# Adjacency loading moved from the sync queue's staging buffer to casting DMAs on the GpSimd queue, with masks made in place

A Trainium2 kernel in raw Bass, reviewed for correctness before it was run.

## The reference

~~~python
import numpy as np
import jax
import jax.numpy as jnp
def _softmax(x, axis=-1):
    return jax.nn.softmax(x, axis=axis)
def _gelu(x):
    return jax.nn.gelu(x, approximate=True)
def _silu(x):
    return jax.nn.silu(x)
def _sigmoid(x):
    return jax.nn.sigmoid(x)
def _layernorm(x, axis=-1, eps=1e-05):
    m = jnp.mean(x, axis=axis, keepdims=True)
    v = jnp.var(x, axis=axis, keepdims=True)
    return (x - m) / jnp.sqrt(v + eps)
def _scatter_add(tgt, idx, src, axis=0):
    return tgt.at[idx].add(src)
def _segment_sum(src, seg, n):
    return jax.ops.segment_sum(src, seg, n)
kernel_name = 'mk_adj_resnorm_d2_adj_r2_86e014'
def setup_inputs(seed: int=0):
    np.random.seed(seed)
    _w = jnp.asarray
    def _rec_inputs():
        import jax
        import jax.numpy as jnp
        _gk = jax.random.key(seed)
        x = -0.0002928 + 1 * jax.random.normal(jax.random.fold_in(_gk, 1), (16, 512, 256), jnp.float32)
        _a = jax.random.bernoulli(jax.random.fold_in(_gk, 2), 0.00390625, (16, 512, 512))
        _a = jnp.logical_or(_a, jnp.swapaxes(_a, -1, -2))
        _a = jnp.logical_or(_a, jnp.eye(512, dtype=bool))
        adj = _a.astype(jnp.int32)
        return (x, adj)
    x, adj = _rec_inputs()
    def _L0_gnn_setup():
        import jax, jax.numpy as jnp
        import numpy as np
        L = 3
        D = 256
        B, N = (8, 512)
        EPS = 1e-05
        def layernorm(x, gamma, beta):
            mu = jnp.mean(x, axis=-1, keepdims=True)
            var = jnp.var(x, axis=-1, keepdims=True)
            return (x - mu) * jax.lax.rsqrt(var + EPS) * gamma + beta
        key = jax.random.key(seed)
        ks = jax.random.split(key, 12)
        s = 1.0 / np.sqrt(D)
        node_features = jax.random.normal(ks[0], (B, N, D), dtype=jnp.float32)
        adjacency_matrix = jax.random.randint(ks[1], (B, N, N), 0, 2, dtype=jnp.int32)
        return {'node_features': node_features, 'adjacency_matrix': adjacency_matrix, 'attn_w': jax.random.normal(ks[2], (L, 2 * D), dtype=jnp.float32) * (1.0 / np.sqrt(2 * D)), 'attn_b': jax.random.normal(ks[3], (L,), dtype=jnp.float32) * 0.01, 'W1': jax.random.normal(ks[4], (L, D, 4 * D), dtype=jnp.float32) * s, 'b1': jnp.zeros((L, 4 * D), dtype=jnp.float32), 'W2': jax.random.normal(ks[5], (L, 4 * D, D), dtype=jnp.float32) * (1.0 / np.sqrt(4 * D)), 'b2': jnp.zeros((L, D), dtype=jnp.float32), 'g1': jnp.ones((L, D), dtype=jnp.float32), 'beta1': jnp.zeros((L, D), dtype=jnp.float32), 'g2': jnp.ones((L, D), dtype=jnp.float32), 'beta2': jnp.zeros((L, D), dtype=jnp.float32)}
    _L0_gnn_all = _L0_gnn_setup()
    _L0_gnn_in = {k: v for k, v in _L0_gnn_all.items() if k in ('attn_w', 'attn_b', 'W1', 'b1', 'W2', 'b2', 'g1', 'beta1', 'g2', 'beta2')}
    del _L0_gnn_all
    def _L1_gnn_setup():
        import jax, jax.numpy as jnp
        import numpy as np
        ALPHA = 0.2
        K_NUM = 16
        NEG_INF = -9000000000000000.0
        key = jax.random.key(seed)
        k1, k2, k3, k4 = jax.random.split(key, 4)
        B, N, F_in, F_out = (4, 1024, 256, 256)
        h = jax.random.normal(k1, (B, N, F_in), dtype=jnp.float32)
        adj = jax.random.randint(k2, (B, N, N), 0, 2, dtype=jnp.int32)
        def xavier(k, shape, gain=1.414):
            fan_in, fan_out = (shape[0], shape[1])
            bound = gain * np.sqrt(6.0 / (fan_in + fan_out))
            return jax.random.uniform(k, shape, jnp.float32, -bound, bound)
        W = xavier(k3, (F_in, F_out))
        a = xavier(k4, (2 * F_out, 1))
        return {'h': h, 'adj': adj, 'W': W, 'a': a}
    _L1_gnn_all = _L1_gnn_setup()
    _L1_gnn_in = {k: v for k, v in _L1_gnn_all.items() if k in ('W', 'a')}
    del _L1_gnn_all
    return {'x': x, 'adj': adj, 'L0_gnn_attn_w': _L0_gnn_in['attn_w'], 'L0_gnn_attn_b': _L0_gnn_in['attn_b'], 'L0_gnn_W1': _L0_gnn_in['W1'], 'L0_gnn_b1': _L0_gnn_in['b1'], 'L0_gnn_W2': _L0_gnn_in['W2'], 'L0_gnn_b2': _L0_gnn_in['b2'], 'L0_gnn_g1': _L0_gnn_in['g1'], 'L0_gnn_beta1': _L0_gnn_in['beta1'], 'L0_gnn_g2': _L0_gnn_in['g2'], 'L0_gnn_beta2': _L0_gnn_in['beta2'], 'L1_gnn_W': _L1_gnn_in['W'], 'L1_gnn_a': _L1_gnn_in['a']}
def reference(x, adj, L0_gnn_attn_w, L0_gnn_attn_b, L0_gnn_W1, L0_gnn_b1, L0_gnn_W2, L0_gnn_b2, L0_gnn_g1, L0_gnn_beta1, L0_gnn_g2, L0_gnn_beta2, L1_gnn_W, L1_gnn_a):
    import jax
    import jax.numpy as jnp
    def _L0_gnn_ref(node_features, adjacency_matrix, attn_w, attn_b, W1, b1, W2, b2, g1, beta1, g2, beta2):
        import jax, jax.numpy as jnp
        import numpy as np
        L = 3
        D = 256
        B, N = (8, 512)
        EPS = 1e-05
        def layernorm(x, gamma, beta):
            mu = jnp.mean(x, axis=-1, keepdims=True)
            var = jnp.var(x, axis=-1, keepdims=True)
            return (x - mu) * jax.lax.rsqrt(var + EPS) * gamma + beta
        n = adjacency_matrix.shape[-1]
        mask = adjacency_matrix.astype(jnp.float32) + jnp.eye(n, dtype=jnp.float32) > 0
        x = node_features
        d = x.shape[-1]
        for l in range(attn_w.shape[0]):
            si = x @ attn_w[l, :d]
            sj = x @ attn_w[l, d:]
            scores = si[:, :, None] + sj[:, None, :] + attn_b[l]
            scores = jnp.where(scores >= 0, scores, 0.2 * scores)
            scores = jnp.where(mask, scores, -jnp.inf)
            attn = jax.nn.softmax(scores, axis=-1)
            agg = jnp.einsum('bij,bjd->bid', attn, x)
            h = layernorm(x + agg, g1[l], beta1[l])
            ff = jax.nn.gelu(h @ W1[l] + b1[l], approximate=False) @ W2[l] + b2[l]
            x = layernorm(h + ff, g2[l], beta2[l])
        return x
    def _L1_gnn_ref(h, adj, W, a):
        import jax, jax.numpy as jnp
        import numpy as np
        ALPHA = 0.2
        K_NUM = 16
        NEG_INF = -9000000000000000.0
        F_out = W.shape[1]
        Wh = jnp.einsum('bnf,fo->bno', h, W)
        a1, a2 = (a[:F_out, 0], a[F_out:, 0])
        e_src = Wh @ a1
        e_dst = Wh @ a2
        e = e_src[:, :, None] + e_dst[:, None, :]
        e = jnp.where(e > 0, e, ALPHA * e)
        e = jnp.where(adj > 0, e, NEG_INF)
        attention = jax.nn.softmax(e, axis=2)
        topk_vals = jax.lax.top_k(attention, K_NUM)[0]
        kth = topk_vals[:, :, -1:]
        attention = jnp.where(attention < kth, 0.0, attention)
        h_prime = jnp.einsum('bij,bjo->bio', attention, Wh)
        return jax.nn.elu(h_prime)
    x = _layernorm(x + _L0_gnn_ref(x, adj, L0_gnn_attn_w, L0_gnn_attn_b, L0_gnn_W1, L0_gnn_b1, L0_gnn_W2, L0_gnn_b2, L0_gnn_g1, L0_gnn_beta1, L0_gnn_g2, L0_gnn_beta2), axis=-1)
    x = _layernorm(x + _L1_gnn_ref(x, adj, L1_gnn_W, L1_gnn_a), axis=-1)
    return x
_drawn_inputs = setup_inputs
def setup_inputs(seed=0):
    import zlib
    import numpy as np
    out = dict(_drawn_inputs(seed))
    spreads = {'L0_gnn_b1': (0.0, 0.1),
     'L0_gnn_b2': (0.0, 0.1),
     'L0_gnn_g1': (1.0, 0.2),
     'L0_gnn_beta1': (0.0, 0.1),
     'L0_gnn_g2': (1.0, 0.2),
     'L0_gnn_beta2': (0.0, 0.1)}
    factors = {'L0_gnn_attn_b': 64.0}
    for name, (base, spread) in spreads.items():
        noise = np.random.default_rng([zlib.crc32(name.encode()), seed]).standard_normal(out[name].shape)
        drawn = base * np.exp(spread * noise) if base else spread * noise
        out[name] = jnp.asarray(drawn.astype(out[name].dtype))
    for name, factor in factors.items():
        out[name] = (out[name] * factor).astype(out[name].dtype)
    return out
~~~

## The kernel before

This version passed the check below.

~~~python
import concourse.bass as bass
from concourse import mybir
from contextlib import ExitStack
B, N, D, F = 16, 512, 256, 1024
FFN_LAYERS = 3
LAST = FFN_LAYERS
LAYERS = FFN_LAYERS + 1
P = 128
NT = N // P
DT = D // P
FT = F // P
EPS = 1e-5
SLOPE = 0.2
MASKED = 9e15
TOP = 16
STREAMS = LAYERS
ORDER = (2, 1, 0, 3)
ROUNDS = B + LAYERS - 1
SLOTS = ROUNDS * LAYERS
BODY = STREAMS * LAYERS
FIRST_STEP = -3
LOOP_FIRST = (LAYERS - 1) * LAYERS + 1
LOOP_COUNT = (SLOTS - LAYERS * (LAYERS - 1) - 3 - LOOP_FIRST) // BODY
def slot(j):
    if not 0 <= j < SLOTS:
        return None
    layer = ORDER[j % LAYERS]
    b = j // LAYERS - layer
    return (layer, b) if 0 <= b < B else None
def is_ffn(j):
    return slot(j) is not None and slot(j)[0] < FFN_LAYERS
def is_last(j):
    return slot(j) is not None and slot(j)[0] == LAST
def is_skip(j):
    return slot(j) is not None and slot(j)[0] == FFN_LAYERS - 1
def is_first(j):
    return slot(j) is not None and slot(j)[0] == 0
def is_any(j):
    return slot(j) is not None
def before(kind, j):
    return sum(1 for m in range(max(0, min(j, SLOTS))) if kind(m))
class Step:
    def __init__(self, k, turn=None):
        self.k, self.turn = k, turn
    def count(self, kind, j, per, extra=0):
        c = per * before(kind, j) + extra
        if self.turn is None:
            return c
        return self.turn * (per * (before(kind, LOOP_FIRST + BODY) - before(kind, LOOP_FIRST))) + c
    def batch(self, j):
        b = slot(j)[1]
        return b if self.turn is None else self.turn * STREAMS + b
def run_steps(engine, step):
    for k in range(FIRST_STEP, LOOP_FIRST):
        step(Step(k))
    with engine.Fori(0, LOOP_COUNT) as turn:
        for k in range(LOOP_FIRST, LOOP_FIRST + BODY):
            step(Step(k, turn))
    for k in range(LOOP_FIRST + LOOP_COUNT * BODY, SLOTS + 1):
        step(Step(k))
def gnn_kernel(nc, x, adj, attn_w, attn_b, W1, b1, W2, b2, g1, beta1, g2, beta2, W, a, out):
    f32, f32r, bf16, i32 = (mybir.dt.float32, mybir.dt.float32r, mybir.dt.bfloat16, mybir.dt.int32)
    ALU = mybir.AluOpType
    ACT = mybir.ActivationFunctionType
    x_v = x.rearrange("b (t p) d -> b p t d", p=P)
    out_v = out.rearrange("b (t p) d -> b p t d", p=P)
    adj_v = adj.rearrange("b (t p) j -> b t p j", p=P)
    ctx = ExitStack()
    with ctx:
        def sb(name, shape, dt=f32):
            return ctx.enter_context(nc.sbuf_tensor(name, shape, dt))
        def bank(name):
            return ctx.enter_context(nc.psum_tensor(name, [P, 512], f32))
        def sem(name):
            return ctx.enter_context(nc.semaphore(name))
        w1h = sb("w1h", [P, FFN_LAYERS, DT, F], f32r)
        w1l = sb("w1l", [P, FFN_LAYERS, DT, F], f32r)
        w2h = sb("w2h", [P, FFN_LAYERS, FT, D], f32r)
        w2l = sb("w2l", [P, FFN_LAYERS, FT, D], f32r)
        wg = sb("wg", [P, DT, D])
        attn_b_w = sb("attn_b_w", [P, FFN_LAYERS, 2, D])
        a_b = sb("a_b", [P, 2, D])
        b2_b = sb("b2_b", [P, FFN_LAYERS, D])
        g1_b = sb("g1_b", [P, FFN_LAYERS, D])
        beta1_b = sb("beta1_b", [P, FFN_LAYERS, D])
        g2_b = sb("g2_b", [P, FFN_LAYERS, D])
        beta2_b = sb("beta2_b", [P, FFN_LAYERS, D])
        attn_bias = sb("attn_bias", [P, FFN_LAYERS])
        b1_col = sb("b1_col", [P, FFN_LAYERS * FT])
        ident = sb("ident", [P, P])
        minus_half = sb("minus_half", [P, NT])
        waited = sb("waited", [P, NT])
        feat = [sb(f"feat{q}", [P, NT, D]) for q in range(STREAMS)]
        mask = [sb(f"mask{q}", [P, NT, N], bf16) for q in range(STREAMS)]
        adj_in = sb("adj_in", [P, N // 2], i32)
        x_again = sb("x_again", [P, NT, D])
        wh = sb("wh", [P, NT, D])
        prob = [sb(f"prob{i}", [P, NT, N]) for i in range(2)]
        small = sb("small", [P, N])
        relu = sb("relu", [P, N])
        hid = [sb(f"hid{i}", [P, NT, D]) for i in range(2)]
        hTh = sb("hTh", [P, DT, N], f32r)
        hTl = sb("hTl", [P, DT, N], f32r)
        gh = sb("gh", [P, 2, N], f32r)
        gl = sb("gl", [P, 2, N], f32r)
        dot = sb("dot", [P, 2, 2, NT])
        source = sb("source", [P, 2, NT])
        carrier = sb("carrier", [P, NT])
        low = sb("low", [P, 2, NT])
        den = sb("den", [P, 2, NT])
        rden = sb("rden", [P, NT])
        top = sb("top", [P, 2, TOP])
        stats = {n: sb(f"stats_{n}", [P, NT, 6]) for n in ("att", "fin", "ffn", "skip")}
        mom = {n: sb(f"mom_{n}", [P, NT, 2]) for n in ("att", "fin", "ffn", "skip")}
        veps = {n: sb(f"veps_{n}", [P, NT]) for n in ("att", "fin", "ffn", "skip")}
        rstd = {n: sb(f"rstd_{n}", [P, NT]) for n in ("att", "fin", "ffn", "skip")}
        tb = [bank(f"tb{i}") for i in range(2)]
        fb = [bank(f"fb{i}") for i in range(2)]
        yb = [bank(f"yb{i}") for i in range(2)]
        ab = [bank(f"ab{i}") for i in range(2)]
        sj = tb[0]
        consts_loaded = sem("consts_loaded")
        ident_ready = sem("ident_ready")
        weights_in = [sem(f"weights_in{i}") for i in range(2)]
        weights_hi = sem("weights_hi")
        weights_lo = sem("weights_lo")
        x_loaded = sem("x_loaded")
        adj_loaded = sem("adj_loaded")
        diag_loaded = sem("diag_loaded")
        again_loaded = sem("again_loaded")
        stored = sem("stored")
        hT_out = sem("hT_out")
        pT_out = sem("pT_out")
        agg_out = sem("agg_out")
        sj_out = sem("sj_out")
        up_out = sem("up_out")
        down_out = sem("down_out")
        xT_out = sem("xT_out")
        wh_out = sem("wh_out")
        hTh_done = sem("hTh_done")
        pT_copied = sem("pT_copied")
        small_done = sem("small_done")
        relu_done = sem("relu_done")
        exp_done = sem("exp_done")
        gelu_done = sem("gelu_done")
        xT_copied = sem("xT_copied")
        wh_copied = sem("wh_copied")
        elu_exp = sem("elu_exp")
        hTl_done = sem("hTl_done")
        gl_done = sem("gl_done")
        dots_done = sem("dots_done")
        masked_done = sem("masked_done")
        cut_done = sem("cut_done")
        elu_in = sem("elu_in")
        ab_read = sem("ab_read")
        att_var = sem("att_var")
        att_norm = sem("att_norm")
        fin_sum = sem("fin_sum")
        fin_var = sem("fin_var")
        fin_norm = sem("fin_norm")
        ffn_sum = sem("ffn_sum")
        ffn_var = sem("ffn_var")
        ffn_norm = sem("ffn_norm")
        skip_sum = sem("skip_sum")
        skip_var = sem("skip_var")
        skip_norm = sem("skip_norm")
        mask_made = sem("mask_made")
        diag_made = sem("diag_made")
        bias_made = sem("bias_made")
        plus_b2 = sem("plus_b2")
        att_rstd = sem("att_rstd")
        fin_rstd = sem("fin_rstd")
        ffn_rstd = sem("ffn_rstd")
        skip_rstd = sem("skip_rstd")
        def stream(j):
            return slot(j)[1] % STREAMS
        chunks = []
        for l in range(FFN_LAYERS):
            for d in range(DT):
                chunks.append((W1[l].rearrange("(d p) n -> p d n", p=P)[:, d, :],
                               w1h[:, l, d, :], w1l[:, l, d, :]))
            for h in range(2):
                rows = slice(h * FT // 2, (h + 1) * FT // 2)
                chunks.append((W2[l].rearrange("(f p) n -> p f n", p=P)[:, rows, :],
                               w2h[:, l, rows, :].rearrange("p f n -> p (f n)"),
                               w2l[:, l, rows, :].rearrange("p f n -> p (f n)")))
        def staged(c):
            return hid[c % 2][:, :, :].rearrange("p t d -> p (t d)")
        def load_views():
            yield wg[:, :, :], W.rearrange("(d p) n -> p d n", p=P)
            yield attn_b_w[:, :, :, :].rearrange("p l s d -> p (l s d)"), attn_w.rearrange("l d -> (l d)")
            yield a_b[:, :, :].rearrange("p s d -> p (s d)"), a.rearrange("d o -> (d o)")
            for dst, src in ((b2_b, b2), (g1_b, g1), (beta1_b, beta1), (g2_b, g2), (beta2_b, beta2)):
                yield dst[:, :, :].rearrange("p l d -> p (l d)"), src.rearrange("l d -> (l d)")
            yield attn_bias[:, :], attn_b
        N_CONSTS = 10
        block = ctx.enter_context(nc.Block())
        @block.sync
        def _(sp):
            for n, (dst, src) in enumerate(load_views()):
                if n:
                    src = src.partition_broadcast(P)
                sp.dma_start(dst, src).then_inc(consts_loaded, 16)
            with nc.allow_non_contiguous_dma(reason="one small load of a bias, turned"):
                sp.dma_start(b1_col[:, :], b1.rearrange("l (f p) -> p (l f)", p=P)).then_inc(consts_loaded, 16)
            for c, (src, hi, lo) in enumerate(chunks):
                if c >= 2:
                    sp.wait_ge(weights_lo, c - 1)
                dst = staged(c)
                if len(src.shape) == 3:
                    dst = dst.rearrange("p (f n) -> p f n", n=D)
                sp.dma_start(dst, src).then_inc(weights_in[c % 2], 16)
            def step(s):
                k = s.k
                if is_skip(k):
                    if before(is_skip, k):
                        sp.wait_ge(skip_sum, s.count(is_skip, k, 1))
                    sp.dma_start(x_again[:, :, :], x_v[s.batch(k)]).then_inc(again_loaded, 16)
                j = k + 3
                if is_first(j):
                    for u in range(2 * NT):
                        if u == 0 and before(is_last, j):
                            sp.wait_ge(diag_made, s.count(is_last, j, NT))
                        elif u or before(is_first, j):
                            sp.wait_ge(mask_made, s.count(is_first, j, 2 * NT, u))
                        cols = slice(u % 2 * (N // 2), (u % 2 + 1) * (N // 2))
                        sp.dma_start(adj_in[:, :], adj_v[s.batch(j), u // 2][:, cols]).then_inc(adj_loaded, 16)
                    if is_last(k):
                        sp.wait_ge(fin_sum, s.count(is_last, k + 1, 1))
                    sp.dma_start(feat[stream(j)][:, :, :], x_v[s.batch(j)]).then_inc(x_loaded, 16)
                if is_last(j):
                    for t in range(NT):
                        if t == 0 and is_first(j - 1):
                            sp.wait_ge(mask_made, s.count(is_first, j, 2 * NT))
                        else:
                            sp.wait_ge(diag_made, s.count(is_last, j, NT, t))
                        sp.dma_start(adj_in[:, 0:P], adj_v[s.batch(j), t][:, t * P:(t + 1) * P])\
                          .then_inc(diag_loaded, 16)
                if is_last(k - 1):
                    sp.wait_ge(fin_norm, s.count(is_last, k, 1))
                    sp.dma_start(out_v[s.batch(k - 1)], hid[(k - 1) % 2][:, :, :]).then_inc(stored, 16)
            run_steps(sp, step)
            sp.wait_ge(stored, 16 * B)
        @block.gpsimd
        def _(pool):
            g = nc.gpsimd
            g.memset(ident[:, :], 0.0).then_inc(ident_ready, 1)
            g.memset(minus_half[:, :], -0.5).then_inc(ident_ready, 1)
            pool.wait_ge(ident_ready, 2)
            g.affine_select(out=ident[:, :], in_=ident[:, :], compare_op=ALU.not_equal, fill=1.0,
                            base=0, pattern=[[-1, P]], channel_multiplier=1).then_inc(ident_ready, 1)
            pool.wait_ge(ident_ready, 3)
            pool.wait_ge(consts_loaded, 16 * N_CONSTS)
            def power(kind):
                return g.tensor_tensor(rstd[kind][:, :], veps[kind][:, :], minus_half[:, :], ALU.pow)
            def may_wait():
                g.tensor_tensor(waited[:, :], minus_half[:, :], minus_half[:, :], ALU.mult)
                pool.drain()
            def make_mask(s, j, u):
                q, t, h = stream(j), u // 2, u % 2
                pool.wait_ge(adj_loaded, s.count(is_first, j, 16 * 2 * NT, 16 * u + 16))
                may_wait()
                half = mask[q][:, t, h * (N // 2):(h + 1) * (N // 2)]
                made = g.tensor_scalar(half, adj_in[:, :], 0.0, -MASKED, ALU.is_le, ALU.mult)
                if t * P // (N // 2) == h:
                    pool.drain()
                    diag = mask[q][:, t, t * P:(t + 1) * P]
                    made = g.affine_select(out=diag, in_=diag, compare_op=ALU.not_equal, fill=0.0, base=0,
                                           pattern=[[-1, P]], channel_multiplier=1)
                made.then_inc(mask_made, 1)
            def make_diagonal(s, j, t):
                pool.wait_ge(diag_loaded, s.count(is_last, j, 16 * NT, 16 * t + 16))
                may_wait()
                g.tensor_scalar(mask[stream(j)][:, t, t * P:(t + 1) * P], adj_in[:, 0:P], 0.0, -MASKED,
                                ALU.is_le, ALU.mult).then_inc(diag_made, 1)
            def masks(s, j, t):
                if is_first(j):
                    make_mask(s, j, 2 * t)
                    make_mask(s, j, 2 * t + 1)
                if is_last(j):
                    make_diagonal(s, j, t)
            def score_bias(s, j, t):
                if t == 0:
                    pool.wait_ge(small_done, s.count(is_any, j + 1, 1))
                    pool.wait_ge(mask_made, s.count(is_first, j + 1, 2 * NT))
                    if before(is_last, j + 1):
                        pool.wait_ge(diag_made, s.count(is_last, j + 1, NT))
                g.tensor_tensor(prob[j % 2][:, t, :], small[:, :], mask[stream(j)][:, t, :], ALU.add)\
                 .then_inc(bias_made, 1)
            def step(s):
                k = s.k
                if is_ffn(k):
                    l = slot(k)[0]
                    pool.wait_ge(hT_out, s.count(is_ffn, k + 1, DT))
                    h = hid[k % 2][:, :, :]
                    bias = b2_b[:, l:l + 1, :].to_broadcast([P, NT, D])
                    g.tensor_tensor(h, h, bias, ALU.add).then_inc(plus_b2, 1)
                masks(s, k + 3, 0)
                masks(s, k + 3, 1)
                if is_skip(k - 1):
                    pool.wait_ge(skip_var, s.count(is_skip, k, 1))
                    power("skip").then_inc(skip_rstd, 1)
                masks(s, k + 3, 2)
                if is_any(k + 2):
                    score_bias(s, k + 2, 0)
                    score_bias(s, k + 2, 1)
                if is_ffn(k + 1):
                    pool.wait_ge(att_var, s.count(is_ffn, k + 2, 1))
                    power("att").then_inc(att_rstd, 1)
                if is_any(k + 2):
                    score_bias(s, k + 2, 2)
                    score_bias(s, k + 2, 3)
                if is_last(k):
                    pool.wait_ge(fin_var, s.count(is_last, k + 1, 1))
                    power("fin").then_inc(fin_rstd, 1)
                if is_ffn(k):
                    pool.wait_ge(ffn_var, s.count(is_ffn, k + 1, 1))
                    power("ffn").then_inc(ffn_rstd, 1)
                masks(s, k + 3, 3)
            run_steps(pool, step)
        @block.scalar
        def _(act):
            ac = nc.scalar
            for c, (src, hi, lo) in enumerate(chunks):
                act.wait_ge(weights_in[c % 2], 16 * (c // 2 + 1))
                ac.activation(hi, staged(c), ACT.Copy).then_inc(weights_hi, 1)
            act.wait_ge(consts_loaded, 16 * N_CONSTS)
            def exponentials(s, j, t):
                act.wait_ge(masked_done, s.count(is_any, j, NT, t + 1))
                p = prob[j % 2][:, t, :]
                ac.activation(p, p, ACT.Exp, bias=low[:, j % 2, t:t + 1], scale=-1.0,
                              accum_out=den[:, j % 2, t:t + 1]).then_inc(exp_done, 1)
            def copy_pT(s, j, t):
                act.wait_ge(pT_out, s.count(is_any, j, NT, t + 1))
                bank = tb[1] if is_last(j) else tb[t % 2]
                ac.activation(prob[j % 2][:, t, :], bank[:, :], ACT.Copy).then_inc(pT_copied, 1)
            def source_scores(s, j, t):
                if t == 0:
                    act.wait_ge(sj_out, s.count(is_any, j + 1, 1))
                    if before(is_any, j):
                        act.wait_ge(bias_made, s.count(is_any, j, NT))
                    ac.activation(small[:, :], sj[:, :], ACT.Copy, scale=SLOPE).then_inc(small_done, 1)
                if before(is_any, j) or t:
                    act.wait_ge(masked_done, s.count(is_any, j, NT, t))
                ac.activation(relu[:, :], sj[:, :], ACT.Relu, bias=source[:, j % 2, t:t + 1], scale=1.0 - SLOPE)\
                  .then_inc(relu_done, 1)
            def step(s):
                k = s.k
                for t in range(NT):
                    if is_any(k + 1):
                        exponentials(s, k + 1, t)
                    if is_ffn(k) and t in (1, 2):
                        d = t - 1
                        act.wait_ge(hT_out, s.count(is_ffn, k, DT, d + 1))
                        ac.activation(hTh[:, d, :], tb[d][:, :], ACT.Copy).then_inc(hTh_done, 1)
                if is_last(k):
                    act.wait_ge(elu_in, s.count(is_last, k + 1, 1))
                    ac.activation(wh[:, :, :], wh[:, :, :], ACT.Exp).then_inc(elu_exp, 1)
                for f in range(FT):
                    if is_ffn(k):
                        l = slot(k)[0]
                        act.wait_ge(up_out, s.count(is_ffn, k, FT, f + 1))
                        if f >= 2:
                            act.wait_ge(down_out, s.count(is_ffn, k, FT, f - 1))
                        b = b1_col[:, l * FT + f:l * FT + f + 1]
                        ac.activation(gh[:, f % 2, :], fb[f % 2][:, :], ACT.Gelu, bias=b)
                        ac.activation(fb[f % 2][:, :], fb[f % 2][:, :], ACT.Gelu, bias=b).then_inc(gelu_done, 1)
                    if is_last(k + 1):
                        if f == 6:
                            copy_pT(s, k + 1, 0)
                        if f >= 4 and is_any(k + 2):
                            source_scores(s, k + 2, f - 4)
                        if f == 7:
                            for t in range(1, NT):
                                copy_pT(s, k + 1, t)
                    else:
                        if is_any(k + 1) and 2 <= f <= 4:
                            if f == 2:
                                copy_pT(s, k + 1, 0)
                            copy_pT(s, k + 1, f - 1)
                        if f >= 4 and is_any(k + 2):
                            source_scores(s, k + 2, f - 4)
                j = k + 3
                if is_last(j):
                    for d in range(DT):
                        act.wait_ge(xT_out, s.count(is_last, j, DT, d + 1))
                        ac.activation(prob[j % 2][:, d, :], tb[d][:, :], ACT.Copy).then_inc(xT_copied, 1)
                    if before(is_last, j):
                        act.wait_ge(fin_sum, s.count(is_last, j, 1))
                    for h in range(2):
                        act.wait_ge(wh_out, s.count(is_last, j, 2, h + 1))
                        rows = wh[:, 2 * h:2 * h + 2, :].rearrange("p t d -> p (t d)")
                        ac.activation(rows, ab[h][:, :], ACT.Copy).then_inc(wh_copied, 1)
            run_steps(act, step)
        @block.vector
        def _(dve):
            v = nc.vector
            for c, (src, hi, lo) in enumerate(chunks):
                dve.wait_ge(weights_hi, c + 1)
                v.tensor_tensor(lo, staged(c), hi.bitcast(f32), ALU.subtract).then_inc(weights_lo, 1)
            dve.wait_ge(consts_loaded, 16 * N_CONSTS)
            def moments(kind, rows, done):
                dve.drain()
                for t in range(NT):
                    v.bn_aggr(mom[kind][:, t, :], stats[kind][:, t, :])
                dve.drain()
                v.tensor_scalar(veps[kind][:, :], mom[kind][:, :, 1], EPS, None, ALU.add).then_inc(done, 1)
            def variance(kind, rows, done):
                dve.drain()
                for t in range(NT):
                    v.bn_stats(stats[kind][:, t, :], rows[:, t, :])
                moments(kind, rows, done)
            def centre(kind, rows, gamma):
                for t in range(NT):
                    v.scalar_tensor_tensor(out=rows[:, t, :], in0=rows[:, t, :], scalar=mom[kind][:, t, 0:1],
                                           in1=gamma, op0=ALU.subtract, op1=ALU.mult)
                dve.drain()
            def scale(kind, rows, dst, beta, done):
                for t in range(NT):
                    last = v.scalar_tensor_tensor(out=dst[:, t, :], in0=rows[:, t, :], scalar=rstd[kind][:, t:t + 1],
                                                  in1=beta, op0=ALU.mult, op1=ALU.add)
                last.then_inc(done, 1)
            def normalise(kind, rows, done):
                for t in range(NT):
                    last = v.tensor_scalar(rows[:, t, :], rows[:, t, :], mom[kind][:, t, 0:1],
                                           rstd[kind][:, t:t + 1], ALU.subtract, ALU.mult)
                last.then_inc(done, 1)
            def cut(s, j, t):
                p, rest = prob[j % 2][:, t, :], ab[1][:, :]
                dve.wait_ge(exp_done, s.count(is_any, j, NT, t + 1))
                v.tensor_copy(carrier[:, t:t + 1], minus_half[:, t:t + 1])
                v.max(top[:, t % 2, 0:8], p)
                dve.drain()
                v.match_replace(rest, top[:, t % 2, 0:8], p, -1.0)
                dve.drain()
                v.max(top[:, t % 2, 8:16], rest)
                dve.drain()
                v.scalar_tensor_tensor(out=p, in0=p, scalar=top[:, t % 2, TOP - 1:TOP], in1=p,
                                       op0=ALU.is_ge, op1=ALU.mult).then_inc(cut_done, 1)
            def masked_scores(s, j, t):
                dve.wait_ge(relu_done, s.count(is_any, j, NT, t + 1))
                dve.wait_ge(bias_made, s.count(is_any, j, NT, t + 1))
                v.tensor_copy(carrier[:, t:t + 1], minus_half[:, t:t + 1])
                p = prob[j % 2][:, t, :]
                v.tensor_tensor_reduce(out=p, in0=p, in1=relu[:, :], scale=-1.0, scalar=3e38, op0=ALU.add,
                                       op1=ALU.min, accum_out=low[:, j % 2, t:t + 1]).then_inc(masked_done, 1)
            def dots(s, j, n):
                l = slot(j)[0]
                if l == LAST:
                    rows, vec = wh, a_b[:, n, :]
                    dve.wait_ge(wh_copied, s.count(is_last, j + 1, 2))
                else:
                    rows, vec = feat[stream(j)], attn_b_w[:, l, n, :]
                    if l == 0:
                        dve.wait_ge(x_loaded, s.count(is_first, j + 1, 16))
                for t in range(NT):
                    v.tensor_tensor_reduce(out=prob[j % 2][:, 2 * n + t // 2, t % 2 * D:(t % 2 + 1) * D],
                                           in0=rows[:, t, :], in1=vec, scale=1.0, scalar=0.0, op0=ALU.mult,
                                           op1=ALU.add, accum_out=dot[:, j % 2, n, t:t + 1])
                if n == 1:
                    dve.drain()
                    bias = 0.0 if l == LAST else attn_bias[:, l:l + 1]
                    v.tensor_scalar(source[:, j % 2, :], dot[:, j % 2, 0, :], bias, 1.0 - SLOPE,
                                    ALU.add, ALU.mult).then_inc(dots_done, 1)
            def attended(s, j, h):
                q, rows = stream(j), hid[j % 2]
                if h == 0:
                    dve.drain()
                    if is_last(j - 2) or is_last(j) and not is_any(j - 2) and before(is_last, j):
                        dve.wait_ge(stored, s.count(is_last, j, 16))
                    dve.wait_ge(exp_done, s.count(is_any, j + 1, NT))
                    v.reciprocal(rden[:, :], den[:, j % 2, :])
                    dve.drain()
                dve.wait_ge(agg_out, s.count(is_any, j, NT, 2 * h + 2))
                for t in (2 * h, 2 * h + 1):
                    got = ab[h][:, (t % 2) * D:(t % 2 + 1) * D]
                    if is_last(j):
                        last = v.tensor_scalar(rows[:, t, :], got, rden[:, t:t + 1], None, ALU.mult)
                    else:
                        last = v.scalar_tensor_tensor(out=rows[:, t, :], in0=got, scalar=rden[:, t:t + 1],
                                                      in1=feat[q][:, t, :], op0=ALU.mult, op1=ALU.add)
                last.then_inc(ab_read, 1)
                if not is_last(j):
                    dve.drain()
                    for t in (2 * h, 2 * h + 1):
                        v.bn_stats(stats["att"][:, t, :], rows[:, t, :])
            def step(s):
                k = s.k
                if is_ffn(k):
                    for d in range(DT):
                        dve.wait_ge(hTh_done, s.count(is_ffn, k, DT, d + 1))
                        v.tensor_tensor(hTl[:, d, :], tb[d][:, :], hTh[:, d, :].bitcast(f32), ALU.subtract)\
                         .then_inc(hTl_done, 1)
                if is_last(k):
                    attended(s, k, 0)
                    attended(s, k, 1)
                    dve.drain()
                    v.tensor_scalar(wh[:, :, :], hid[k % 2][:, :, :], 0.0, None, ALU.min).then_inc(elu_in, 1)
                if is_ffn(k - 1):
                    l, q, h = slot(k - 1)[0], stream(k - 1), hid[(k - 1) % 2]
                    centre("ffn", h, g2_b[:, l, :])
                    dve.wait_ge(ffn_rstd, s.count(is_ffn, k, 1))
                    scale("ffn", h, feat[q], beta2_b[:, l, :], ffn_norm)
                    dve.drain()
                if is_skip(k - 1):
                    dve.wait_ge(again_loaded, s.count(is_skip, k, 16))
                    v.tensor_tensor(feat[q][:, :, :], feat[q][:, :, :], x_again[:, :, :], ALU.add)\
                     .then_inc(skip_sum, 1)
                    variance("skip", feat[q], skip_var)
                if is_last(k - 1):
                    dve.wait_ge(fin_rstd, s.count(is_last, k, 1))
                    normalise("fin", hid[(k - 1) % 2], fin_norm)
                for f in range(FT):
                    if is_ffn(k):
                        dve.wait_ge(gelu_done, s.count(is_ffn, k, FT, f + 1))
                        v.tensor_tensor(gl[:, f % 2, :], fb[f % 2][:, :], gh[:, f % 2, :].bitcast(f32), ALU.subtract)\
                         .then_inc(gl_done, 1)
                    if f < 2 and is_any(k + 2):
                        dots(s, k + 2, f)
                    if f == 2 and is_skip(k - 1):
                        dve.wait_ge(skip_rstd, s.count(is_skip, k, 1))
                        normalise("skip", feat[q], skip_norm)
                    if is_last(k + 1) and 2 <= f < 6:
                        cut(s, k + 1, f - 2)
                    if is_ffn(k + 1):
                        l1, h1 = slot(k + 1)[0], hid[(k + 1) % 2]
                        if f == 3:
                            attended(s, k + 1, 0)
                        if f == 5:
                            attended(s, k + 1, 1)
                            moments("att", h1, att_var)
                        if f == 6:
                            centre("att", h1, g1_b[:, l1, :])
                        if f == 7:
                            dve.wait_ge(att_rstd, s.count(is_ffn, k + 2, 1))
                            scale("att", h1, h1, beta1_b[:, l1, :], att_norm)
                    if f >= 4 and is_any(k + 2):
                        masked_scores(s, k + 2, f - 4)
                if is_last(k):
                    h = hid[k % 2]
                    dve.wait_ge(elu_exp, s.count(is_last, k + 1, 1))
                    v.scalar_tensor_tensor(out=wh[:, :, :], in0=wh[:, :, :], scalar=-1.0,
                                           in1=feat[stream(k)][:, :, :], op0=ALU.add, op1=ALU.add)
                    dve.drain()
                    v.scalar_tensor_tensor(out=h[:, :, :], in0=h[:, :, :], scalar=0.0, in1=wh[:, :, :],
                                           op0=ALU.max, op1=ALU.add).then_inc(fin_sum, 1)
                    variance("fin", h, fin_var)
                if is_ffn(k):
                    h = hid[k % 2]
                    dve.wait_ge(down_out, s.count(is_ffn, k + 1, FT))
                    dve.wait_ge(plus_b2, s.count(is_ffn, k + 1, 1))
                    for i in range(2):
                        rows = h[:, 2 * i:2 * i + 2, :].rearrange("p t d -> p (t d)")
                        last = v.tensor_tensor(rows, yb[i][:, :], rows, ALU.add)
                    last.then_inc(ffn_sum, 1)
                    variance("ffn", h, ffn_var)
            run_steps(dve, step)
        @block.tensor
        def _(pe):
            te = nc.tensor
            pe.wait_ge(ident_ready, 3)
            pe.wait_ge(consts_loaded, 16 * N_CONSTS)
            pe.wait_ge(weights_lo, len(chunks))
            def transpose4(dst, tiles):
                for n, tile in enumerate(tiles):
                    last = te.transpose(dst[:, n * P:(n + 1) * P], tile, ident[:, :])
                return last
            def targets(s, j):
                pe.wait_ge(dots_done, s.count(is_any, j + 1, 1))
                if is_last(j - 1) and is_ffn(j - 2):
                    pe.wait_ge(hTh_done, s.count(is_ffn, j - 2, DT, 1))
                    pe.wait_ge(hTl_done, s.count(is_ffn, j - 2, DT, 1))
                if is_ffn(j - 1):
                    pe.wait_ge(pT_copied, s.count(is_any, j - 1, NT, 3))
                if before(is_any, j):
                    pe.wait_ge(relu_done, s.count(is_any, j, NT))
                if before(is_last, j + 1):
                    pe.wait_ge(xT_copied, s.count(is_last, j + 1, DT))
                transpose4(sj, [dot[:, j % 2, 1, t:t + 1].to_broadcast([P, P]) for t in range(NT)])\
                    .then_inc(sj_out, 1)
            def turn(s, j, t):
                k = j - 1
                if is_last(j):
                    pe.wait_ge(cut_done, s.count(is_last, j, NT, t + 1))
                else:
                    pe.wait_ge(exp_done, s.count(is_any, j, NT, t + 1))
                b = 1 if is_last(j) else t % 2
                if t == b and not is_last(j):
                    if is_ffn(k):
                        pe.wait_ge(hTh_done, s.count(is_ffn, k, DT, b + 1))
                        pe.wait_ge(hTl_done, s.count(is_ffn, k, DT, b + 1))
                    elif before(is_any, j):
                        pe.wait_ge(relu_done, s.count(is_any, j + 1, NT))
                        pe.wait_ge(pT_copied, s.count(is_any, j, NT))
                elif is_last(j):
                    if t:
                        pe.wait_ge(pT_copied, s.count(is_any, j, NT, t))
                    elif is_ffn(k):
                        pe.wait_ge(hTh_done, s.count(is_ffn, k, DT, b + 1))
                        pe.wait_ge(hTl_done, s.count(is_ffn, k, DT, b + 1))
                else:
                    pe.wait_ge(pT_copied, s.count(is_any, j, NT, t - 1))
                if t < 2 and before(is_last, j + 2):
                    pe.wait_ge(xT_copied, s.count(is_last, j + 2, DT))
                transpose4(tb[b], [prob[j % 2][:, t, i * P:(i + 1) * P] for i in range(NT)]).then_inc(pT_out, 1)
            def aggregate(s, j, t):
                x_rows = wh if is_last(j) else feat[stream(j)]
                if t % 2 == 0:
                    if before(is_any, j):
                        pe.wait_ge(ab_read, s.count(is_any, j, 2))
                    if before(is_last, j + 2):
                        pe.wait_ge(wh_copied, s.count(is_last, j + 2, 2))
                pe.wait_ge(pT_copied, s.count(is_any, j, NT, t + 1))
                for i in range(NT):
                    last = te.matmul(ab[t // 2][:, (t % 2) * D:(t % 2 + 1) * D],
                                     prob[j % 2][:, t, i * P:(i + 1) * P], x_rows[:, i, :],
                                     start=(i == 0), stop=(i == NT - 1))
                last.then_inc(agg_out, 1)
            def up(s, k, f):
                l = slot(k)[0]
                if f >= 2:
                    pe.wait_ge(gl_done, s.count(is_ffn, k, FT, f - 1))
                elif before(is_ffn, k):
                    pe.wait_ge(gl_done, s.count(is_ffn, k, FT))
                cols = slice(f * P, (f + 1) * P)
                for n, (w, h) in enumerate([(w1h, hTh), (w1l, hTh), (w1h, hTl)]):
                    for d in range(DT):
                        if f == 0 and n != 1:
                            pe.wait_ge((hTh_done, None, hTl_done)[n], s.count(is_ffn, k, DT, d + 1))
                        last = te.matmul(fb[f % 2][:, :], w[:, l, d, cols], h[:, d, :],
                                         start=(n == 0 and d == 0), stop=(n == 2 and d == DT - 1))
                last.then_inc(up_out, 1)
            def down(s, k, f):
                l = slot(k)[0]
                if f == 0 and before(is_ffn, k):
                    pe.wait_ge(ffn_sum, s.count(is_ffn, k, 1))
                pe.wait_ge(gl_done, s.count(is_ffn, k, FT, f + 1))
                for t in range(NT):
                    rows = yb[t // 2][:, (t % 2) * D:(t % 2 + 1) * D]
                    for n, (g, w) in enumerate([(gh, w2h), (gh, w2l), (gl, w2h)]):
                        last = te.matmul(rows, g[:, f % 2, t * P:(t + 1) * P], w[:, l, f, :],
                                         start=(f == 0 and n == 0 and t % 2 == 0),
                                         stop=(f == FT - 1 and n == 2), skip_group_check=True)
                last.then_inc(down_out, 1)
            def step(s):
                k = s.k
                if is_ffn(k):
                    pe.wait_ge(att_norm, s.count(is_ffn, k + 1, 1))
                    pe.wait_ge(pT_copied, s.count(is_any, k + 1, NT))
                    if before(is_any, k + 2):
                        pe.wait_ge(relu_done, s.count(is_any, k + 2, NT))
                    if before(is_last, k + 3):
                        pe.wait_ge(xT_copied, s.count(is_last, k + 3, DT))
                    for d in range(DT):
                        transpose4(tb[d], [hid[k % 2][:, t, d * P:(d + 1) * P] for t in range(NT)]).then_inc(hT_out, 1)
                    up(s, k, 0)
                    up(s, k, 1)
                for f in range(FT):
                    if is_ffn(k):
                        down(s, k, f)
                        if f + 2 < FT:
                            up(s, k, f + 2)
                    if is_last(k + 1):
                        if f == 2 and is_any(k + 2):
                            targets(s, k + 2)
                        if f >= 4:
                            turn(s, k + 1, f - 4)
                        if f >= 5:
                            aggregate(s, k + 1, f - 5)
                        if f == 7:
                            aggregate(s, k + 1, 3)
                    else:
                        if is_any(k + 1):
                            if f == 0:
                                turn(s, k + 1, 0)
                                turn(s, k + 1, 1)
                            if f in (1, 2):
                                turn(s, k + 1, f + 1)
                            if 1 <= f <= 4:
                                aggregate(s, k + 1, f - 1)
                        if f == 2 and is_any(k + 2):
                            targets(s, k + 2)
                j = k + 3
                if is_last(j):
                    q = stream(j)
                    pe.wait_ge(skip_norm, s.count(is_skip, k, 1))
                    pe.wait_ge(pT_copied, s.count(is_any, k + 2, NT))
                    pe.wait_ge(relu_done, s.count(is_any, k + 3, NT))
                    pe.wait_ge(ab_read, s.count(is_any, k + 2, 2))
                    for d in range(DT):
                        transpose4(tb[d], [feat[q][:, t, d * P:(d + 1) * P] for t in range(NT)]).then_inc(xT_out, 1)
                    for d in range(DT):
                        pe.wait_ge(xT_copied, s.count(is_last, j, DT, d + 1))
                    for t in range(NT):
                        for d in range(DT):
                            last = te.matmul(ab[t // 2][:, (t % 2) * D:(t % 2 + 1) * D],
                                             prob[j % 2][:, d, t * P:(t + 1) * P], wg[:, d, :],
                                             start=(d == 0), stop=(d == DT - 1))
                        if t % 2:
                            last.then_inc(wh_out, 1)
            run_steps(pe, step)
_INS = ["x", "adj", "L0_gnn_attn_w", "L0_gnn_attn_b", "L0_gnn_W1", "L0_gnn_b1", "L0_gnn_W2", "L0_gnn_b2",
        "L0_gnn_g1", "L0_gnn_beta1", "L0_gnn_g2", "L0_gnn_beta2", "L1_gnn_W", "L1_gnn_a"]
_OUT = (B, N, D)
def kernel(**inputs):
    import numpy as np
    import concourse.bacc as bacc
    from concourse import mybir as mb
    from concourse.bass_utils import run_bass_kernel_spmd
    nc = bacc.Bacc("TRN2", target_bir_lowering=False, num_devices=1)
    arrays, args = {}, []
    for name in _INS:
        v = np.ascontiguousarray(inputs[name])
        arrays[f"in_{name}"] = v
        args.append(nc.dram_tensor(f"in_{name}", v.shape, mb.dt.from_np(v.dtype), kind="ExternalInput").ap())
    args.append(nc.dram_tensor("out_0", _OUT, mb.dt.float32, kind="ExternalOutput").ap())
    gnn_kernel(nc, *args)
    r = run_bass_kernel_spmd(nc, [arrays], core_ids=[0])
    return r.results[0]["out_0"]
~~~

## The change

The adjacency matrix now goes straight into the bf16 mask tiles through GpSimd DMAs that cast int32 to bf16, so the `adj_in` staging buffer and its half-tile handshakes disappear. `load_adjacency` prefetches one step before `masks` turns the 0/1 values into 0 or -9e15 in place. Layer 3 reloads only the diagonal blocks. In its steps the sync engine is left with the loads of `x` and the stores.

~~~diff
--- before.py
+++ after.py
@@ -63,9 +63,9 @@
     ALU = mybir.AluOpType
     ACT = mybir.ActivationFunctionType
     x_v = x.rearrange("b (t p) d -> b p t d", p=P)
     out_v = out.rearrange("b (t p) d -> b p t d", p=P)
-    adj_v = adj.rearrange("b (t p) j -> b t p j", p=P)
+    adj_v = adj.rearrange("b (t p) j -> b p t j", p=P)
     ctx = ExitStack()
     with ctx:
         def sb(name, shape, dt=f32):
             return ctx.enter_context(nc.sbuf_tensor(name, shape, dt))
@@ -91,9 +91,8 @@
         minus_half = sb("minus_half", [P, NT])
         waited = sb("waited", [P, NT])
         feat = [sb(f"feat{q}", [P, NT, D]) for q in range(STREAMS)]
         mask = [sb(f"mask{q}", [P, NT, N], bf16) for q in range(STREAMS)]
-        adj_in = sb("adj_in", [P, N // 2], i32)
         x_again = sb("x_again", [P, NT, D])
         wh = sb("wh", [P, NT, D])
         prob = [sb(f"prob{i}", [P, NT, N]) for i in range(2)]
         small = sb("small", [P, N])
@@ -217,26 +216,11 @@
                         sp.wait_ge(skip_sum, s.count(is_skip, k, 1))
                     sp.dma_start(x_again[:, :, :], x_v[s.batch(k)]).then_inc(again_loaded, 16)
                 j = k + 3
                 if is_first(j):
-                    for u in range(2 * NT):
-                        if u == 0 and before(is_last, j):
-                            sp.wait_ge(diag_made, s.count(is_last, j, NT))
-                        elif u or before(is_first, j):
-                            sp.wait_ge(mask_made, s.count(is_first, j, 2 * NT, u))
-                        cols = slice(u % 2 * (N // 2), (u % 2 + 1) * (N // 2))
-                        sp.dma_start(adj_in[:, :], adj_v[s.batch(j), u // 2][:, cols]).then_inc(adj_loaded, 16)
                     if is_last(k):
                         sp.wait_ge(fin_sum, s.count(is_last, k + 1, 1))
                     sp.dma_start(feat[stream(j)][:, :, :], x_v[s.batch(j)]).then_inc(x_loaded, 16)
-                if is_last(j):
-                    for t in range(NT):
-                        if t == 0 and is_first(j - 1):
-                            sp.wait_ge(mask_made, s.count(is_first, j, 2 * NT))
-                        else:
-                            sp.wait_ge(diag_made, s.count(is_last, j, NT, t))
-                        sp.dma_start(adj_in[:, 0:P], adj_v[s.batch(j), t][:, t * P:(t + 1) * P])\
-                          .then_inc(diag_loaded, 16)
                 if is_last(k - 1):
                     sp.wait_ge(fin_norm, s.count(is_last, k, 1))
                     sp.dma_start(out_v[s.batch(k - 1)], hid[(k - 1) % 2][:, :, :]).then_inc(stored, 16)
             run_steps(sp, step)
@@ -255,41 +239,47 @@
                 return g.tensor_tensor(rstd[kind][:, :], veps[kind][:, :], minus_half[:, :], ALU.pow)
             def may_wait():
                 g.tensor_tensor(waited[:, :], minus_half[:, :], minus_half[:, :], ALU.mult)
                 pool.drain()
-            def make_mask(s, j, u):
-                q, t, h = stream(j), u // 2, u % 2
-                pool.wait_ge(adj_loaded, s.count(is_first, j, 16 * 2 * NT, 16 * u + 16))
-                may_wait()
-                half = mask[q][:, t, h * (N // 2):(h + 1) * (N // 2)]
-                made = g.tensor_scalar(half, adj_in[:, :], 0.0, -MASKED, ALU.is_le, ALU.mult)
-                if t * P // (N // 2) == h:
-                    pool.drain()
-                    diag = mask[q][:, t, t * P:(t + 1) * P]
-                    made = g.affine_select(out=diag, in_=diag, compare_op=ALU.not_equal, fill=0.0, base=0,
-                                           pattern=[[-1, P]], channel_multiplier=1)
-                made.then_inc(mask_made, 1)
-            def make_diagonal(s, j, t):
-                pool.wait_ge(diag_loaded, s.count(is_last, j, 16 * NT, 16 * t + 16))
-                may_wait()
-                g.tensor_scalar(mask[stream(j)][:, t, t * P:(t + 1) * P], adj_in[:, 0:P], 0.0, -MASKED,
-                                ALU.is_le, ALU.mult).then_inc(diag_made, 1)
+            def load_adjacency(s, j):
+                if is_first(j):
+                    if before(is_any, j - 2):
+                        pool.wait_ge(bias_made, s.count(is_any, j - 2, NT))
+                    g.dma_start(mask[stream(j)][:, :, :], adj_v[s.batch(j)]).then_inc(adj_loaded, 16)
+                if is_last(j):
+                    pool.wait_ge(bias_made, s.count(is_any, j - 6, NT))
+                    for t in range(NT):
+                        cols = slice(t * P, (t + 1) * P)
+                        g.dma_start(mask[stream(j)][:, t, cols], adj_v[s.batch(j)][:, t, cols])\
+                         .then_inc(diag_loaded, 16)
             def masks(s, j, t):
                 if is_first(j):
-                    make_mask(s, j, 2 * t)
-                    make_mask(s, j, 2 * t + 1)
+                    if t == 0:
+                        pool.wait_ge(adj_loaded, s.count(is_first, j + 1, 16))
+                        may_wait()
+                    tile = mask[stream(j)][:, t, :]
+                    g.tensor_scalar(tile, tile, 0.0, -MASKED, ALU.is_le, ALU.mult)
+                    pool.drain()
+                    diag = mask[stream(j)][:, t, t * P:(t + 1) * P]
+                    g.affine_select(out=diag, in_=diag, compare_op=ALU.not_equal, fill=0.0, base=0,
+                                    pattern=[[-1, P]], channel_multiplier=1).then_inc(mask_made, 1)
                 if is_last(j):
-                    make_diagonal(s, j, t)
+                    if t == 0:
+                        pool.wait_ge(diag_loaded, s.count(is_last, j + 1, 16 * NT))
+                        may_wait()
+                    diag = mask[stream(j)][:, t, t * P:(t + 1) * P]
+                    g.tensor_scalar(diag, diag, 0.0, -MASKED, ALU.is_le, ALU.mult).then_inc(diag_made, 1)
             def score_bias(s, j, t):
                 if t == 0:
                     pool.wait_ge(small_done, s.count(is_any, j + 1, 1))
-                    pool.wait_ge(mask_made, s.count(is_first, j + 1, 2 * NT))
+                    pool.wait_ge(mask_made, s.count(is_first, j + 1, NT))
                     if before(is_last, j + 1):
                         pool.wait_ge(diag_made, s.count(is_last, j + 1, NT))
                 g.tensor_tensor(prob[j % 2][:, t, :], small[:, :], mask[stream(j)][:, t, :], ALU.add)\
                  .then_inc(bias_made, 1)
             def step(s):
                 k = s.k
+                load_adjacency(s, k + 4)
                 if is_ffn(k):
                     l = slot(k)[0]
                     pool.wait_ge(hT_out, s.count(is_ffn, k + 1, DT))
                     h = hid[k % 2][:, :, :]
~~~

## The check

The check is the build for the chip, then a run in the instruction-level simulator with its race detector on. The run must end, and the outputs must be finite and agree with the reference within bounds. The ways it can end:

A. it passes
B. a data race: two accesses to the same memory (SBUF, PSUM or DRAM) that nothing orders, a PSUM bank conflict among them
C. a semaphore race: a wait that different increments can meet, or an increment or clear that is not ordered with a wait and can change what the wait sees
D. deadlock or hang: instructions wait on each other for ever, whether the build finds the cycle, the simulator stops, or the run times out
E. NaN or inf turns up in an output or on the way
F. wrong values: finite, but they differ from the reference by more than the check allows
G. a read of memory that was never written or still holds another tile's data, or an access out of bounds
H. the build refuses the kernel: no space, an operand or instruction that the hardware rules do not allow, or a check of the builder such as low-precision accumulation
I. the chip stops the program with an error

## The review, before the run

Slot map: layer 0 of batch b is slot 4b+2, layer 1 is 4b+5, layer 2 is 4b+8 and layer 3 is 4b+15. The loop covers steps 13 to 60 in three turns of 16.

**Mask tile reuse.** Batch b+4 takes over `mask[q]` with a load in step 4b+14. It waits `bias_made` for `count(is_any, j - 2, NT)`, which covers every slot through 4b+15. The last reader is `score_bias` of slot 4b+15, issued in step 4b+13. The diagonal load in step 4b+11 waits through slot 4b+8, the layer 2 reader, issued in step 4b+6. Both waits concern earlier instructions of the same engine, so they can neither deadlock nor arrive early.

**Counts.** `mask_made` is now NT per first slot: one increment per tile, on the `affine_select` after a drain. `score_bias` waits NT per first slot. `diag_made` stays at NT. Over a turn the loop adds 16 any-slots, 4 first and 4 last, and all shifted indices (j-2 from 16, j-6 from 13) lie in the regular region. No sync wait on either semaphore remains.

**New DMA semaphores.** `adj_loaded` has one load in flight: issued in step j-4, waited in j-3, next issued in step j. `diag_loaded` has four in flight, but the only wait is for all 64, so partial arrivals cannot satisfy it.

**Cast, layout, numerics.** A casting DMA belongs on GpSimd, as the Trainium skill's "DMA: Bandwidth & Descriptors" requires. Shapes match: `b p t j` against `[P, NT, N]`. 0 and 1 are exact in bf16. The in-place `tensor_scalar` has identical input and output patterns. The drain before `affine_select` is kept.

**What the removed waits also did.** In the old sync program, the adjacency loads before each `x` load waited on `mask_made`. For j=6 the last of them needed `mask_made` ≥ 15, which GpSimd reaches only in step 3. By then `score_bias(2)` had waited `small_done`, which follows `sj_out`, `dots_done`, and finally the vector engine's wait on `x_loaded` for slot 2. So each `x` load was issued after the previous one had been consumed.

That chain is gone. The only guard left before the `x` load is `if is_last(k): sp.wait_ge(fin_sum, ...)`. The first four loads, j = 2, 6, 10, 14, fall in steps k = -1, 3, 7, 11. `slot(k)` is None at each, since layer 3 starts at slot 15.

No other wait intervenes. `is_skip` first holds at k=8, where `before(is_skip, 8)` is 0, and the first store is at k=16. The first stop is `skip_sum` at k=12. Sync therefore issues four `x` loads back to back, all with `.then_inc(x_loaded, 16)`.

The vector engine waits `dve.wait_ge(x_loaded, s.count(is_first, j + 1, 16))`, that is 16, 32, 48, 64. The wait for 16 in step 0 can be met by a mixture of increments from loads into `feat0` to `feat3`. Nothing orders the second load's increment after that wait.

The skill's DMA page says completion is not FIFO per issuing engine, and that two DMAs in flight on one semaphore can satisfy a wait before the first has landed. The kernel elsewhere avoids this: `weights_in` has two semaphores, and `x_again` waits `skip_sum`. In the loop `fin_sum` still serialises the `x` loads, so the exposure is confined to the prologue. The destinations differ, so no write overlaps another write.

**Least trusted place:** `x_loaded` in steps -1 to 11 of the sync program. The code could pass only if the detector treats DMAs from one issuing queue as completing in order.

Build risks are a register-indexed casting DMA from GpSimd and int32 as the cast source. Both look permitted. SBUF use falls.

A 0.24, B 0.07, C 0.60, D 0.02, E 0.01, F 0.02, G 0.01, H 0.02, I 0.01.

Forecast: C

## The result

The version failed with a semaphore race.

~~~text
SemaphoreRace: DVE (I-3315) waits for semaphore $106 x_loaded >= 16, which can be met by SP (I-84) (incremented it to 16) and also by SP (I-88) (incremented it to 64): on hardware the wait may pass after either.
~~~

## The repair

A later version passed the same check. Against the failing version:

~~~diff
--- before.py
+++ after.py
@@ -219,6 +219,8 @@
                 if is_first(j):
                     if is_last(k):
                         sp.wait_ge(fin_sum, s.count(is_last, k + 1, 1))
+                    elif before(is_first, j):
+                        sp.wait_ge(dots_done, s.count(is_any, j - 3, 1))
                     sp.dma_start(feat[stream(j)][:, :, :], x_v[s.batch(j)]).then_inc(x_loaded, 16)
                 if is_last(k - 1):
                     sp.wait_ge(fin_norm, s.count(is_last, k, 1))
@@ -244,9 +246,11 @@
                 if is_first(j):
                     if before(is_any, j - 2):
                         pool.wait_ge(bias_made, s.count(is_any, j - 2, NT))
+                        may_wait()
                     g.dma_start(mask[stream(j)][:, :, :], adj_v[s.batch(j)]).then_inc(adj_loaded, 16)
                 if is_last(j):
                     pool.wait_ge(bias_made, s.count(is_any, j - 6, NT))
+                    may_wait()
                     for t in range(NT):
                         cols = slice(t * P, (t + 1) * P)
                         g.dma_start(mask[stream(j)][:, t, cols], adj_v[s.batch(j)][:, t, cols])\
~~~

## Which parts matter

Each of these was run through the same check:

- only the part of the repair at lines 222 to 222 (from `sp.dma_start(feat[stream(j)][:, :, :], x_v[s.batch(j)]).then_inc(x_loa`) of the failing version: passed the check
- only the part of the repair at lines 247 to 247 (from `g.dma_start(mask[stream(j)][:, :, :], adj_v[s.batch(j)]).then_inc(adj_`) of the failing version: failed with a semaphore race, as before
- only the part of the repair at lines 250 to 250 (from `for t in range(NT):`) of the failing version: failed with a semaphore race, as before

## Why

**The fault.** The failing version deletes the sync engine's adjacency loads together with their waits, chiefly `sp.wait_ge(mask_made, s.count(is_first, j, 2 * NT, u))`. What remains before `sp.dma_start(feat[stream(j)][:, :, :], x_v[s.batch(j)]).then_inc(x_loaded, 16)` is `if is_last(k):` with a wait on `fin_sum`.

`ORDER = (2, 1, 0, 3)` puts layer 0 of batch b in slot 4b+2 and layer 3 in slot 4b+15. The `x` load for slot j is issued in step k = j-3, so the first four loads (j = 2, 6, 10, 14) come in steps -1, 3, 7 and 11. The first layer 3 slot is 15, so `is_last(k)` is false for all four.

No other sync wait falls between them. The `x_again` load of step 8 has `before(is_skip, 8)` equal to 0 and skips its wait. The first `skip_sum` wait is in step 12, and the first store is in step 16.

The sync engine therefore issues four loads on `x_loaded`, taking it to 16, 32, 48 and 64, without waiting for any consumer. The vector engine waits `dve.wait_ge(x_loaded, s.count(is_first, j + 1, 16))`, first for 16 in step 0. The tool names that wait, and gives SP (I-84) at 16 and SP (I-88) at 64 as the increments that can meet it. If sync numbering is consecutive, the span of five fits the four `x` loads plus the `x_again` load of step 8.

**What used to order it.** For j = 6 the old loads waited up to `mask_made` ≥ 8 + 7 = 15, which GpSimd reaches in step 3. Earlier, in step 0, GpSimd's `score_bias` for slot 2 waits on `small_done`. That follows `sj_out`, then `dots_done`, then the vector engine's wait on `x_loaded`. Deleting the loads cut this chain.

**The repair.** The lines that matter are `elif before(is_first, j):` and `sp.wait_ge(dots_done, s.count(is_any, j - 3, 1))`. The first load, j = 2, has no predecessor and skips the wait. For j = 6 the count is 1 (slot 2). For j = 10 it is 3 (slots 2, 5, 6). For j = 14 it is 6 (slots 2, 5, 6, 8, 9, 10).

In each case the last counted slot is the previous layer 0 slot. Its `dots_done` increment follows the vector engine's `x_loaded` wait for that slot. So the next load cannot be issued until the wait for the previous one has passed, and only one `x` load is in flight.

This cures the fault rather than silencing the check, because it adds a real dependency. From k = 15 on, `is_last(k)` holds at every `x` load and `fin_sum` does the same work.

Run alone, this part passed. Each added `may_wait()` in `load_adjacency`, run alone, failed with the same race, so those two lines do not touch this fault and the check does not need them. What purpose they serve is not shown.

The evidence does not settle why the tool pairs the first increment with the fourth rather than the second. It also does not show whether giving each `feat` tile its own semaphore would pass; that was not run.

## On a chip

It can do harm on a chip: the Trainium skill's page "DMA: Bandwidth & Descriptors" says the SDMA engines finish independently, and that two DMAs in flight on one semaphore can fill a count before the earlier one has landed, with stale partitions observed on trn2. Here `dots` could read rows of the first `feat` tile that have not arrived. How often the timing would allow it is not shown, since only the simulator's check was run.

## The review in hindsight

The review named the fault and the letter. The deciding step was its section on what the removed waits also did. It followed `mask_made` back through `small_done`, `sj_out` and `dots_done` to the wait on `x_loaded`, and so saw that deleting the adjacency loads also unordered the `x` loads.

It then put numbers on the remaining guard: "`slot(k)` is None at each, since layer 3 starts at slot 15". That gave four unguarded loads and the wait for 16, the same wait and the same top value of 64 that the tool printed.

Its claim that the exposure is confined to the prologue agrees with the repair. The new wait takes effect only at j = 6, 10 and 14, and that part alone passed.

## What to carry to other kernels

When a change removes a DMA stream from an engine's program, list every wait that leaves with it and ask which later instructions on that engine were held back by those waits. For each semaphore shared by successive DMAs, check whether the next one can be issued before the consumer's wait for the previous one has passed (a single wait for the total of all the loads in flight, as on `diag_loaded`, is a different case), and check the prologue separately, where guards such as `if is_last(k):` are not yet active. One issuing queue does not order completions, and issuing the loads in order is not enough: look for a wait that holds back the next issue until the previous load has been waited for, or for a separate semaphore for each load in flight.
